# A change to a kernel

A Trainium2 kernel in raw Bass. Each change is traced through the code before it is run; then its result is given, and at the end why.

## The inputs

From the reference program:

~~~python
kernel_name = 'mk_adaln_ffn_d1_seqx_r8_6dcb56'
~~~

The reference program's inputs, by name, type and shape:

~~~text
x: float32 [16, 128, 256]
cond_2048: float32 [16, 256]
L0_cond_ada_w: float32 [256, 1536]
L0_cond_ada_b: float32 [1536]
L0_cond_qkv_w: float32 [256, 6144]
L0_cond_qkv_b: float32 [6144]
L0_cond_out_w: float32 [2048, 256]
L0_cond_out_b: float32 [256]
L0_cond_ffn_w1: float32 [256, 1024]
L0_cond_ffn_b1: float32 [1024]
L0_cond_ffn_w2: float32 [1024, 256]
L0_cond_ffn_b2: float32 [256]
L0_ffn_router_w: float32 [16, 256]
L0_ffn_w_gate: float32 [16, 256, 176]
L0_ffn_w_up: float32 [16, 256, 176]
L0_ffn_w_down: float32 [16, 176, 256]
L0_ffn_sh_gate: float32 [256, 704]
L0_ffn_sh_up: float32 [256, 704]
L0_ffn_sh_down: float32 [704, 256]
L0_ffn_sh_gate_w: float32 [256, 1]
~~~

## The kernel

This version passes the check below. Parts that the changes do not touch are left out, as marked.

~~~python
import concourse.bass as bass
from concourse import mybir
from contextlib import ExitStack
B, T, D = 16, 128, 256
H, DH = 16, 128
MLP = 1024
E, TOPK, I_MOE, I_SH = 16, 4, 176, 704
P = 128
KD = D // P
N = 512
TG = B * T // N
BG = N // T
HG = 2
NHG = H // HG
UNITS = NHG * TG
BODY = 2 * TG
SCALE = DH ** -0.5
LN_EPS = 1e-6
# ... lines 19 to 35 left out
BLOCKS = TOPK * ROWS // P + E - 1
RING = 8
Y_RING = 8
EARLY = 11
LOW_V = (0, 1, 2, 3, 4, 6, 9, 10, 12, 13, 14, 15)
LOW_P = (EARLY, 5, 7, 8)
HIGH_ORDER = (EARLY, 0, 1, 2, 3, 4, 6, 5, 7, 8, 9, 10, 12, 13, 14, 15)
LATE_LOADS = 10
HS_ROWS = (E + 1) * ROWS
PAY = 3 * TOPK
# ... lines 46 to 52 stand in the diff
TABLE = 80
def adaln_moe_kernel(nc, x, xT, condT, ada_w, bias, bqk, bv, wqkv, wo, w1, w2, router, shw_in, we_in, table, ident, out):
    f32 = mybir.dt.float32
    f32r = mybir.dt.float32r
    i32 = mybir.dt.int32
    ALU = mybir.AluOpType
    ACT = mybir.ActivationFunctionType
# ... lines 60 to 68 left out
    h_kept = nc.dram_tensor("h_kept", (TG - FRONT_G, P, KD * N), f32).ap()
    with ExitStack() as ctx:
        first_byte = (nc.sbuf_base + 31) // 32 * 32
        def at(name, first, cols, dt=f32):
            return nc.alloc_sbuf_tensor_at(name, [P, cols], dt, offset=first_byte + 4 * first)
        def sem(name):
            return ctx.enter_context(nc.semaphore(name))
# ... lines 76 to 88 left out
        tok_b_area = at("tok_b", 9728, (TG - FRONT_G) * 2 * KD * N, f32r)
        tok_b_raw = at("tok_b_raw", 9728, (TG - FRONT_G) * 2 * KD * N)
# ... lines 91 to 93 left out
        R = E * 2 * EW
        acc_area = at("acc", R, 4096)
        hid_area = at("hid_area", R + 4096, 4096, f32r)
# ... lines 97 to 114 left out
        hid_hl = hid_area[:, :].rearrange("p (r s n) -> p r s n", r=4, s=2)
        hid_late = hid_b_area[:, :].rearrange("p (r s n) -> p r s n", r=2, s=2)
        wqkv_hl = arena_a[:, 0:6144].rearrange("p (r s k n) -> p r s k n", r=2, s=2, k=KD)
        wo_hl = x2_area[:, 2048:4096].rearrange("p (r s h n) -> p r s h n", r=2, s=2, h=HG)
        o_hl = hid_area[:, 0:2048].rearrange("p (s h n) -> p s h n", s=2, h=HG)
# ... lines 120 to 123 left out
        bv_sb = sb("bv_sb", [P, 2, HG * DH])
        bqk_sb = sb("bqk_sb", [P, 2, 2 * HG])
# ... lines 126 to 129 left out
        id_sb = sb("id_sb", [P, P])
        stats = sb("stats", [P, BG, 6])
        mv = sb("mv", [P, 2, BG, 2])
        veps = sb("veps", [P, 2, BG])
        rstd = sb("rstd", [P, 2, BG])
        fixed = sb("fixed", [P, 8])
        mhalf, ones = fixed[:, 0:BG], fixed[:, BG:BG + 1]
        rmax = sb("rmax", [P, 2, BG])
        negm = sb("negm", [P, 2, BG])
        rsum = sb("rsum", [P, 2, BG])
# ... lines 140 to 145 stand in the diff
        dest = sb("dest", [P, BLOCKS], i32)
        block_we = sb("block_we", [P, BLOCKS], i32)
        block_row = sb("block_row", [P, BLOCKS], i32)
        ada_w_sb = acc[:, :, 0:1536]
        def slot(where, first, d=D):
            return where[:, first:first + 1024].rearrange("p (b d) -> p b d", d=d)
        x_in = [slot(work1, 1024), slot(work1, 3072)]
        xhat1 = [slot(work2, 2048), slot(work2, 3072)]
        mod1 = [slot(work2, 1024, N), slot(raw, 2048, N)]
        raw_qkv = [raw[:, r * 2048:r * 2048 + 1536].rearrange("p (k n) -> p k n", k=KD) for r in range(2)]
        raw_o = [raw[:, r * 2048 + 1536:r * 2048 + 2048].rearrange("p (h n) -> p h n", h=HG) for r in range(2)]
        qT = work1[:, 0:2048].rearrange("p (r h n) -> p r h n", r=2, h=HG)
        kT = work1[:, 2048:4096].rearrange("p (r h n) -> p r h n", r=2, h=HG)
# ... lines 159 to 163 left out
        x_turned, xhat2, mod2 = slot(raw, 0, N), slot(raw, 1024), slot(raw, 2048, N)
        yT = [slot(raw, 3072, N), slot(work1, 0, N)]
        hT, part, gel = slot(work1, 1024, N), slot(work1, 2048, N), slot(work1, 3072, N)
        def gelu_of(g, c):
            return bank[c % 2][:, :] if g == 0 else gel[:, c % 2]
        route_at = [0]
        def routed(many, n):
            first = route_at[0]
            route_at[0] += many * n
            return work2[:, first:first + many * n].rearrange("p (b e) -> p b e", b=many)
# ... lines 174 to 187 left out
        taken, blocks_of, ends, jump, done, past = (routed(1, E)[:, 0] for _ in range(6))
        be, brow, first_row = (routed(1, 8)[:, 0, 0:1] for _ in range(3))
        route_at[0] = block_limit = max(route_at[0], 2912)
        bslot = routed(1, TABLE)[:, 0]
        spread = hid_area[:, 2048:2048 + 2 * TABLE].rearrange("p (s n) -> p s n", s=2)
        assert route_at[0] <= 4096 and small_at[0] <= (nc.sbuf_usable_end - first_byte) // 4
        def const_of(first, many):
            return const[:, first:first + many]
        block_at = [0]
        def blocks_own(many, n):
            first = block_at[0]
            block_at[0] += many * n
            return [work2[:, first + n * r:first + n * (r + 1)] for r in range(many)]
# ... lines 201 to 204 left out
        hT_b = hid_area[:, 2048:3072].rearrange("p (r s n) -> p r s n", r=2, s=2)
        hidT_b = hid_area[:, 3072:4096].rearrange("p (r s n) -> p r s n", r=2, s=2)
# ... lines 207 to 223 left out
        def late_part(n, raw_of):
            what, c = LATE[n]
            many = KD * N
# ... lines 227 to 230 left out
            if raw_of:
                return tok_b_raw[:, (2 * c + 1) * many:(2 * c + 2) * many]
            return tok_b_area[:, 2 * c * many:(2 * c + 1) * many], tok_b_area[:, (2 * c + 1) * many:(2 * c + 2) * many]
        def expert(e, s):
            return wE_flat[:, (2 * e + s) * EW:(2 * e + s + 1) * EW]
        bank = [ctx.enter_context(nc.psum_tensor(f"bank{i}", [P, N], f32)) for i in range(8)]
        PROJ, SC_BANK, PT, OB, OP = bank[0:2], bank[2:4], bank[4], bank[5], bank[6:8]
        GATE, UP, DOWN = bank[0:2], bank[2:4], bank[6:8]
        LOGITS, POS, H_OUT = bank[4], bank[5], [bank[2:4], bank[2:4], bank[2:4], bank[6:8]]
        HT_B, GU_B, HIDT_B, Y_B = bank[4:6], bank[0:2], bank[2:4], bank[6:8]
        TURN1 = [bank[2:4], bank[4:6], bank[6:8], bank[4:6]]
        s_const_loaded = sem("s_const_loaded")
# ... lines 243 to 245 left out
        s_heads_loaded = [sem("s_heads_loaded_0"), sem("s_heads_loaded_1")]
# ... lines 247 to 256 left out
        s_pool_step = sem("s_pool_step")
# ... lines 258 to 261 left out
        s_ada = sem("s_ada")
        s_var = sem("s_var")
        s_rstd = sem("s_rstd")
        s_xhat = sem("s_xhat")
        s_xhat_turned = sem("s_xhat_turned")
        s_mod0 = sem("s_mod0")
# ... lines 268 to 275 stand in the diff
        s_proj = sem("s_proj")
        s_qk_kept = sem("s_qk_kept")
        s_v_kept = sem("s_v_kept")
        s_scores = sem("s_scores")
        s_negmax = sem("s_negmax")
        s_exp = sem("s_exp")
# ... lines 282 to 309 left out
        s_zeros = sem("s_zeros")
# ... lines 311 to 347 left out
        def flat(ap):
            dims = " ".join("abcd"[:len(ap.shape) - 1])
            return ap.rearrange(f"p {dims} -> p ({dims})")
        def halve(eng, hi, lo, whole, done, own):
            eng.tensor_tensor(hi, whole, ones[:, 0:1].to_broadcast(whole.shape), ALU.mult).then_inc(s_pool_step, 1)
            eng.wait_ge(s_pool_step, own)
            eng.tensor_tensor(lo, whole, hi.bitcast(f32), ALU.subtract).then_inc(done, 1)
        def split(eng, halves, whole, done, own):
            halve(eng, flat(halves[:, 0]), flat(halves[:, 1]), flat(whole), done, own)
# ... lines 357 to 360 left out
            return UP[r][:, :] if rows == P else GATE[r][0:rows, :]
        SUMS = (0, 0, 4, 4, 4, 3, 2, 4, 4, 4, 3, 0)
        def pair_of(i):
            return (i + (i >= FRONT)) % 2
        @block.sync
        def _(sp):
# ... lines 367 to 378 stand in the diff
                    sp.dma_start(raw_qkv[r], wqkv[hg]).then_inc(s_heads_loaded[r], 16)
                    sp.dma_start(raw_o[r], wo[hg]).then_inc(s_heads_loaded[r], 16)
                sp.dma_start(bqk_sb[:, r], bqk[hg]).then_inc(s_heads_loaded[r], 16)
                sp.dma_start(bv_sb[:, r], bv[hg].to_broadcast([P, HG * DH])).then_inc(s_heads_loaded[r], 16)
            load_heads(0, 0)
            load_x(1)
            sp.dma_start(ada_w_sb[:, :, 512:1536], ada_w[:, :, 512:1536]).then_inc(s_ada_w_loaded[1], 16)
            for g in range(2, TG):
                sp.wait_ge(s_xhat, g - 1)
                load_x(g)
            sp.wait_ge(s_zeros, 1)
            sp.wait_ge(s_ada_mm, 2)
            sp.dma_start(acc_tok, h_even[:, 0:D].unsqueeze(1).to_broadcast([P, B, D])).then_inc(s_acc_cleared, 16)
            sp.wait_ge(s_mod_low, KD * TG)
            load_heads(1, 1)
            sp.dma_start(router_sb[:, :, :], router).then_inc(s_router_loaded, 16)
            with sp.Fori(1, NHG // 2) as it:
                for r in range(2):
                    sp.wait_ge(s_wo_split, 2 * it + (r - 1))
                    sp.wait_ge(s_v_kept, 16 * it + (8 * r - 8))
                    load_heads(2 * it + r, r)
            sp.wait_ge(s_wo_split, NHG)
# ... lines 401 to 422 left out
            def keep_rows(g):
                sp.wait_ge(s_h, KD * (g + 1))
                sp.dma_start(h_kept[g - FRONT_G], flat(hT)).then_inc(s_kept, 16)
# ... lines 426 to 459 left out
            for n in range(TOPK):
# ... lines 461 to 463 left out
                for m in range(2):
                    some = slice(B // 2 * m, B // 2 * (m + 1))
                    sp.dma_start(y4[:, n, some], ys_all[TOPK - 1 - n][:, some]).then_inc(s_y4_loaded[2 * n + m], 16)
            for q in range(B // 2):
                sp.wait_ge(s_summed, B // 2 * (TOPK - 1) + q + 1)
                each = 1 if q >= B // 2 - BG // 2 else 2
                for t in range(2 * q, 2 * q + 2, each):
                    sp.wait_ge(s_sh_kept, t + each)
                    sp.dma_start(out_all[:, t:t + each], acc_tok[:, t:t + each]).then_inc(s_stored[q % 2], 16)
            for r, stored in enumerate(s_stored):
                many = sum(2 if q >= B // 2 - BG // 2 else 1 for q in range(r, B // 2, 2))
# ... lines 475 to 480 stand in the diff
            pool.memset(mhalf[:, :], -0.5).then_inc(s_pool_step, 1)
            pool.memset(ones[:, :], 1.0).then_inc(s_pool_step, 1)
            own = 2
            def inverse_root(g, r, own):
                pool.wait_ge(s_var, g + 1)
                pool.tensor_scalar(veps[:, r], mv[:, r, :, 1], LN_EPS, None, ALU.add).then_inc(s_pool_step, 1)
# ... lines 487 to 500 stand in the diff
            own += 2
            with pool.Fori(1, NHG // 2) as it:
                for r in range(2):
                    pool.wait_ge(s_heads_loaded[r], 64 * it + 64)
                    pool.wait_ge(s_proj, 48 * it + (24 * r - 24))
                    split(pool, wqkv_hl[:, r], raw_qkv[r], s_wqkv_split, 4 * it + (own - 4 + 2 * r + 1))
                    pool.wait_ge(s_outproj, 16 * it + (8 * r - 8))
                    split(pool, wo_hl[:, r], raw_o[r], s_wo_split, 4 * it + (own - 4 + 2 * r + 2))
            own += 4 * (NHG // 2 - 1)
            pool.wait_ge(s_w1_loaded, 16)
            split(pool, w1_hl, raw_w1, s_w12_split, own + 1)
            pool.wait_ge(s_w2_loaded, 16)
            split(pool, w2_hl, raw_w2, s_w12_split, own + 2)
# ... lines 514 to 528 left out
            def low_expert(e):
                pool.wait_ge(s_we_high, HIGH_ORDER.index(e) + 1)
                hi, lo, whole = expert(e, 0), expert(e, 1), we_raw[e][:, :]
                pool.tensor_tensor(lo, whole, hi.bitcast(f32), ALU.subtract).then_inc(s_we_split_p, 1)
# ... lines 533 to 538 left out
            own = inverse_root(TG, 0, own)
            own = split_shared(0, 2, own)
            own = inverse_root(TG + 1, 1, own)
            own = split_shared(2, SC, own)
            own = inverse_root(TG + 2, 0, own)
# ... lines 544 to 546 left out
            own = inverse_root(TG + 3, 1, own)
# ... lines 548 to 559 left out
        def _(act):
# ... lines 561 to 567 left out
            def modulate1(g):
# ... lines 569 to 572 left out
                if g >= 2:
                    act.wait_ge(s_mod_low, KD * (g - 1))
                modulate(g, TURN1[g], mod1[g % 2], SCALE1, SHIFT1)
            def high1(g, c):
                act.wait_ge(s_mod0 if c == 0 else s_mod1, g + 1)
                nc.scalar.activation(tok_hl[:, g, 0, c], mod1[g % 2][:, c], ACT.Copy).then_inc(s_mod_high, 1)
            def project(it, j, tile):
                act.wait_ge(s_proj, n_of(it, j, 6, tile + 1))
                dst = (qT if tile < HG else kT)[:, j % 2, tile % HG]
                r = (j % BODY) // TG
                nc.scalar.activation(dst, PROJ[tile % 2][:, :], ACT.Identity,
                                     bias=bqk_sb[:, r, tile:tile + 1]).then_inc(s_qk_kept, 1)
            def attend(it, j, more, between=None, scored=None):
                for m in range(2):
# ... lines 587 to 594 left out
                    if more:
                        project(it, j + 1, m)
                for m in range(2):
                    act.wait_ge(s_probs_turned, n_of(it, j, 2, m + 1))
                    nc.scalar.activation(probsT[:, m], PT[:, :].rearrange("p (i n) -> p i n", i=4), ACT.Copy)\
                        .then_inc(s_probsT_kept, 1)
                    if more:
                        project(it, j + 1, 2 + m)
                    if between:
                        between(m)
                    act.wait_ge(s_attended, n_of(it, j, 2, m + 1))
# ... lines 606 to 628 stand in the diff
            modulate1(3)
            attend(0, 0, True, None, lambda m: high1(3, m))
            with act.Fori(0, NHG // 2 - 1) as it:
                for j in range(1, BODY + 1):
                    if j == TG - 1:
                        act.wait_ge(s_heads_loaded[1], 64 * it + 64)
                    if j == BODY - 1:
                        act.wait_ge(s_heads_loaded[0], 64 * it + 128)
                    attend(it, j, True)
            def high_expert(e):
                n = HIGH_ORDER.index(e)
                act.wait_ge(s_we_loaded[n % LATE_LOADS], 16 * (n // LATE_LOADS + 1))
                nc.scalar.activation(expert(e, 0), we_raw[e][:, :], ACT.Copy).then_inc(s_we_high, 1)
            def second_norm(g):
                act.wait_ge(s_xhat_turned, TG + g + 1)
                if g >= 1:
                    act.wait_ge(s_mod_low, KD * (TG + g))
                modulate(g, bank[6:8] if g == 0 else bank[2:4], mod2, SCALE2, SHIFT2)
            def second_high(g):
                act.wait_ge(s_mod0, TG + g + 1)
                nc.scalar.activation(x2_hl[:, g % 2, 0, 0], mod2[:, 0], ACT.Copy).then_inc(s_mod_high, 1)
                act.wait_ge(s_mod1, TG + g + 1)
                nc.scalar.activation(x2_hl[:, g % 2, 0, 1], mod2[:, 1], ACT.Copy).then_inc(s_mod_high, 1)
            def high_h(g):
                for c in range(KD):
                    act.wait_ge(s_h, KD * g + c + 1)
                    nc.scalar.activation(tok_hl[:, g, 0, c], hT[:, c], ACT.Copy).then_inc(s_h_high, 1)
# ... lines 656 to 659 left out
            def keep_h(r):
# ... lines 661 to 665 left out
                for m in range(2):
                    nc.scalar.activation(h_tok[r % 2][:, 2 * m:2 * m + 2, 0:D],
                                         H_OUT[r][m][:, :].rearrange("p (b d) -> p b d", b=2), ACT.Copy).then_inc(s_h_kept, 1)
# ... lines 669 to 673 left out
            for j in range(1, BODY):
                if j == TG - 1:
                    act.wait_ge(s_heads_loaded[1], 64 * NHG // 2)
                attend(NHG // 2 - 1, j, j < BODY - 1, norm_of_first if j == BODY - 2 else None)
            for g in range(TG):
                if g == 1:
                    high_expert(EARLY)
                for c in range(F1):
# ... lines 682 to 685 left out
                    nc.scalar.activation(gelu_of(g, c), bank[c % 2][:, :], ACT.Gelu,
                                         bias=bias_sb[:, B1 + c:B1 + c + 1]).then_inc(s_gelu, 1)
                    act.wait_ge(s_gelu, k + 1)
                    nc.scalar.activation(hid_hl[:, (c + 2) % 4, 0], gelu_of(g, c), ACT.Copy).then_inc(s_ff_high, 1)
# ... lines 690 to 700 left out
            def late_high(n):
# ... lines 702 to 706 left out
                nc.scalar.activation(late_part(n, False)[0], late_part(n, True), ACT.Copy).then_inc(s_late_high, 1)
# ... lines 708 to 714 left out
            def shared_high(i):
# ... lines 716 to 720 left out
                nc.scalar.activation(sh_hid[i >= FRONT][0:rows, r, 0], gated(i, rows), ACT.Copy)\
                    .then_inc(s_hidden_high, 1)
            def high_hT(i):
# ... lines 724 to 726 left out
                nc.scalar.activation(hT_b[:, i % 2, 0], HT_B[i % 2][:, 0:D], ACT.Copy).then_inc(s_hT_high, 1)
# ... lines 728 to 732 left out
            def high_hidT(i):
# ... lines 734 to 736 left out
                nc.scalar.activation(hidT_b[0:MAIN, i % 2, 0, 0:P], HIDT_B[i % 2][0:MAIN, 0:P], ACT.Copy)
                nc.scalar.activation(hidT_b[0:REST, i % 2, 0, P:2 * P], HIDT_B[i % 2][0:REST, P:2 * P], ACT.Copy)\
                    .then_inc(s_hidT_high, 1)
            def keep_y(i):
# ... lines 741 to 744 left out
                nc.scalar.activation(y_blk[i % Y_RING], Y_B[i % 2][:, 0:D], ACT.Copy,
# ... lines 746 to 793 left out
        def _(dve):
            own = 0
            def modulation(first, many, own):
                wide = nc.vector.tensor_tensor(
                    ada_sb[:, first:first + many],
                    bank[6 + first // 4 % 2][:, 0:many * B].rearrange("p (c b) -> p c b", b=B),
                    bias_sb[:, ADA_B + first:ADA_B + first + many].unsqueeze(2).to_broadcast([P, many, B]), ALU.add)
# ... lines 801 to 803 left out
                nc.vector.tensor_scalar(ada_sb[:, c:c + KD], ada_sb[:, c:c + KD], 1.0, None, ALU.add)\
# ... lines 805 to 810 left out
            def statistics(source, r, own):
                for b in range(BG):
                    nc.vector.bn_stats(out=stats[:, b], in_=source(b)).then_inc(s_vector_step, 1)
                dve.wait_ge(s_vector_step, own + BG)
                for b in range(BG):
                    last = nc.vector.bn_aggr(out=mv[:, r, b], in_=stats[:, b])
                last.then_inc(s_var, 1)
                return own + BG
            def normalise(g, source, target, r):
                dve.wait_ge(s_rstd, g + 1)
                for b in range(BG):
                    last = nc.vector.tensor_scalar(target[:, b], source(b), mv[:, r, b, 0:1], rstd[:, r, b:b + 1],
                                                   ALU.subtract, ALU.mult)
                last.then_inc(s_xhat, 1)
            def low_half(target, whole, high):
# ... lines 826 to 834 stand in the diff
                normalise(g, lambda b: x_in[g % 2][:, b], xhat1[g % 2], g % 2)
            def modulate_slice(g, turned, target, scale, shift):
                for b in range(BG):
                    at = BG * g + b
                    last = nc.vector.tensor_scalar(target[:, 1, b * T:b * T + T], turned[1][:, b * T:b * T + T],
                                                   ada_sb[:, scale + 1, at:at + 1], ada_sb[:, shift + 1, at:at + 1],
                                                   ALU.mult, ALU.add)
# ... lines 842 to 845 left out
            def low1(g):
                for c in range(KD):
                    dve.wait_ge(s_mod_high, KD * g + c + 1)
                    low_half(tok_hl[:, g, 1, c], mod1[g % 2][:, c], tok_hl[:, g, 0, c])\
                        .then_inc(s_mod_low, 1)
            own = statistics1(0, own)
            normalise1(0)
# ... lines 853 to 864 stand in the diff
            modulate1(1)
            normalise1(2)
            low1(1)
            own = statistics1(3, own)
            dve.wait_ge(s_ada_mm, 2)
            own = modulation(4, 8, own)
# ... lines 871 to 885 left out
            def add_projection(it, j):
                g = j % TG
                for m in range(KD):
                    dve.wait_ge(s_outproj, n_of(it, j, 2, m + 1))
                    here = acc[:, m, N * g:N * g + N]
                    nc.vector.tensor_tensor(here, OP[m][:, :], here, ALU.add).then_inc(s_acc_added, 1)
            def project_v(it, j, tile):
                dve.wait_ge(s_proj, n_of(it, j, 6, 4 + tile + 1))
                r = (j % BODY) // TG
                nc.vector.tensor_tensor(v_sb[:, j % 2, 2 * tile:2 * tile + 2],
                                        PROJ[tile][:, :].rearrange("p (b n) -> p b n", b=2),
                                        bv_sb[:, r].unsqueeze(1).to_broadcast([P, 2, HG * DH]), ALU.add)\
                    .then_inc(s_v_kept, 1)
            def low_o(it, j, m):
                dve.wait_ge(s_o_high, n_of(it, j, 2, m + 1))
                low_half(o_hl[:, 1, :, 256 * m:256 * m + 256], OB[:, :].rearrange("p (h n) -> p h n", h=HG),
# ... lines 902 to 909 left out
            dve.wait_ge(s_heads_loaded[0], 64)
# ... lines 911 to 917 left out
            with dve.Fori(0, NHG // 2 - 1) as it:
                for j in range(BODY):
                    if j == TG - 1:
                        dve.wait_ge(s_heads_loaded[1], 64 * it + 64)
                    if j == BODY - 1:
                        dve.wait_ge(s_heads_loaded[0], 64 * it + 128)
# ... lines 924 to 928 left out
            def gated_attention(g):
                if g >= 2:
                    dve.wait_ge(s_h, KD * (g - 1))
                for c in range(KD):
                    nc.vector.scalar_tensor_tensor(out=by_batch(yT[g % 2][:, c]),
                                                   in0=by_batch(acc[:, c, N * g:N * g + N]),
                                                   scalar=bias_sb[:, OUT_B + c:OUT_B + c + 1], in1=ada_of(GATE1 + c, g),
                                                   op0=ALU.add, op1=ALU.mult).then_inc(s_gated, 1)
            def residual(g):
                dve.wait_ge(s_gated, KD * (g + 1))
                dve.wait_ge(s_x2_loaded, 16 * (g + 1))
                for c in range(KD):
                    nc.vector.tensor_tensor(yT[g % 2][:, c], x_turned[:, c], yT[g % 2][:, c], ALU.add).then_inc(s_y, 1)
            def source(g):
                return lambda b: bank[(6 if g == 0 else 4) + b // 2][:, D * (b % 2):D * (b % 2) + D]
            def statistics2(g, own):
                dve.wait_ge(s_y_turned, g + 1)
                return statistics(source(g), g % 2, own)
            def normalise2(g):
                normalise(TG + g, source(g), xhat2, g % 2)
            def modulate2(g):
                dve.wait_ge(s_xhat_turned, TG + g + 1)
                modulate_slice(g, bank[6:8] if g == 0 else bank[2:4], mod2, SCALE2, SHIFT2)
            def low2(g):
                for c in range(KD):
                    dve.wait_ge(s_mod_high, KD * (TG + g) + c + 1)
                    low_half(x2_hl[:, g % 2, 1, c], mod2[:, c], x2_hl[:, g % 2, 0, c]).then_inc(s_mod_low, 1)
            it = NHG // 2 - 1
            for j in range(BODY - 3):
                if j == TG - 1:
                    dve.wait_ge(s_heads_loaded[1], 64 * NHG // 2)
# ... lines 960 to 1002 left out
            def shift_logits(r, own):
                dve.wait_ge(s_logits_kept, r + 1)
                own = step(nc.vector.tensor_reduce(small(0), logits[:, :, 0:E], AX.X, ALU.max), own)
                nc.vector.tensor_tensor(shifted, logits[:, :, 0:E], along(small(0)), ALU.subtract).then_inc(s_shifted, 1)
                return own
            def probabilities(r, own):
                dve.wait_ge(s_router_exp, r + 1)
                nc.vector.tensor_reduce(small(1), expd[:, :, 0:E], AX.X, ALU.add).then_inc(s_vector_step, 1)
                own = step(nc.vector.tensor_scalar(small(6), expd[:, :, E], 1.0, None, ALU.add), own + 1)
# ... lines 1012 to 1014 left out
            def largest(own):
# ... lines 1016 to 1018 left out
                own = step(nc.vector.tensor_reduce(small(3), top[:, :, 0:TOPK], AX.X, ALU.add), own)
# ... lines 1020 to 1035 left out
            def slots(r, own):
                some = slice(BG * r, BG * r + BG)
# ... lines 1038 to 1040 left out
                own = step(nc.vector.scalar_tensor_tensor(
                    out=key, in0=POS[:, 0:BG * E].rearrange("p (b e) -> p b e", b=BG), scalar=1.0,
                    in1=taken.unsqueeze(1).to_broadcast([P, BG, E]), op0=ALU.add, op1=ALU.add), own)
                nc.vector.tensor_tensor(taken, POS[:, BG * E:BG * E + E], taken, ALU.add).then_inc(s_vector_step, 1)
# ... lines 1045 to 1049 left out
                nc.vector.tensor_scalar(slot_of[:, some], top2[:, :, 0:TOPK], -1.0, None, ALU.add).then_inc(s_vector_step, 1)
                own = step(nc.vector.tensor_tensor(match, key.unsqueeze(2).to_broadcast(four),
                                                   top2[:, :, 0:TOPK].unsqueeze(3).to_broadcast(four), ALU.is_equal), own + 1)
                own = step(nc.vector.tensor_tensor(match, match, comb[:, some, 0:E].unsqueeze(2).to_broadcast(four),
# ... lines 1054 to 1057 left out
                nc.vector.tensor_copy(h_tok[r % 2][:, :, D + TOPK:D + 2 * TOPK],
                                      const_of(C_DEST, B * TOPK).rearrange("p (b k) -> p b k", k=TOPK)[:, some])\
                    .then_inc(s_vector_step, 1)
                nc.vector.tensor_reduce(h_tok[r % 2][:, :, D + 2 * TOPK:HROW], match, AX.X, ALU.add).then_inc(s_slots, 1)
                return own + 2
            def make_h(g, own):
                dve.wait_ge(s_ff_down, g + 1)
                for c in range(KD):
                    nc.vector.scalar_tensor_tensor(out=by_batch(part[:, c]), in0=by_batch(DOWN[c][:, :]),
                                                   scalar=bias_sb[:, B2 + c:B2 + c + 1], in1=ada_of(GATE2 + c, g),
                                                   op0=ALU.add, op1=ALU.mult).then_inc(s_vector_step, 1)
# ... lines 1069 to 1073 left out
                for c in range(KD):
                    dve.wait_ge(s_vector_step, own + c + 1)
                    nc.vector.tensor_tensor(hT[:, c], part[:, c], yT[g % 2][:, c], ALU.add).then_inc(s_h, 1)
                return own + KD
            def low_h(g):
                for c in range(KD):
                    dve.wait_ge(s_h_high, KD * g + c + 1)
                    low_half(tok_hl[:, g, 1, c], hT[:, c], tok_hl[:, g, 0, c]).then_inc(s_h_low, 1)
            def add_last(m):
                dve.wait_ge(s_outproj, KD * (UNITS - 1) + m + 1)
                here = acc[:, m, N * (TG - 1):N * TG]
                nc.vector.tensor_tensor(here, OP[m][:, :], here, ALU.add).then_inc(s_acc_added, 1)
            for g in range(TG):
                if g >= 1:
                    own = make_h(g - 1, own)
                for c in range(F1):
# ... lines 1090 to 1092 left out
                    low_half(hid_hl[:, (c + 2) % 4, 1], gelu_of(g, c), hid_hl[:, (c + 2) % 4, 0]).then_inc(s_ff_low, 1)
# ... lines 1094 to 1137 left out
            def shared_low(i):
# ... lines 1139 to 1143 left out
                low_half(low, gated(i, rows), hid[0:rows, r, 0]).then_inc(s_hidden_low, 1)
            def keep_shared(g):
# ... lines 1146 to 1151 left out
                for b in range(BG):
# ... lines 1153 to 1155 left out
                    nc.vector.scalar_tensor_tensor(out=acc_tok[:, t], in0=DOWN[b // 2][:, D * (b % 2):D * (b % 2) + D],
                                                   scalar=comb[:, t, E:EG], in1=acc_tok[:, t], op0=ALU.mult,
                                                   op1=ALU.add).then_inc(s_sh_kept, 1)
            def ranges(own):
                base, ramp = const_of(C_BASE, E), const_of(C_RAMP, E)
                own = step(nc.vector.tensor_tensor(taken, taken, base, ALU.subtract), own)
                own = step(nc.vector.tensor_tensor(over, taken.unsqueeze(2).to_broadcast([P, E, E]),
                                                   ramp.unsqueeze(1).to_broadcast([P, E, E]), ALU.is_gt), own)
                own = step(nc.vector.tensor_reduce(blocks_of, over, AX.X, ALU.add), own)
                own = step(nc.vector.tensor_scalar(blocks_of, blocks_of, 1.0, None, ALU.max), own)
                nc.vector.tensor_tensor_scan(out=ends, data0=const_of(C_ONES, E), data1=blocks_of, initial=0.0,
                                             op0=ALU.mult, op1=ALU.add).then_inc(s_vector_step, 1)
                nc.vector.tensor_scalar(jump, blocks_of, -float(P), float(ROWS), ALU.mult, ALU.add).then_inc(s_vector_step, 1)
                return own + 2
            def blocks(own):
                dve.wait_ge(s_vector_step, own)
                own = step(nc.vector.tensor_scalar(done, ends, const_of(C_ROW, 1), None, ALU.is_le), own)
                nc.vector.tensor_reduce(be, done, AX.X, ALU.add).then_inc(s_vector_step, 1)
                own = step(nc.vector.tensor_tensor(past, done, jump, ALU.mult), own + 1)
                own = step(nc.vector.tensor_reduce(brow, past, AX.X, ALU.add), own)
                nc.vector.tensor_scalar(spread[:, 0], id_sb[:, 0:TABLE], be, None, ALU.mult).then_inc(s_vector_step, 1)
                own = step(nc.vector.tensor_tensor(first_row, brow, const_of(C_FIRST, 1), ALU.add), own + 1)
                nc.vector.tensor_scalar(spread[:, 1], id_sb[:, 0:TABLE], first_row, None, ALU.mult).then_inc(s_table, 1)
                return own
            def blocks_by_row():
                dve.wait_ge(s_positions, TG + 1)
                nc.vector.tensor_scalar(bslot, POS[:, TABLE:2 * TABLE], const_of(C_SLOT, 1), None, ALU.add)
                nc.vector.tensor_scalar(block_we[:, :], POS[:, 0:BLOCKS], float(E - 1), float(2 * EW), ALU.min, ALU.mult)
                nc.vector.tensor_copy(block_row[:, :], POS[:, TABLE:TABLE + BLOCKS]).then_inc(s_table, 1)
            def low_hT(i):
                dve.wait_ge(s_hT_high, i + 1)
                low_half(hT_b[:, i % 2, 1], HT_B[i % 2][:, 0:D], hT_b[:, i % 2, 0]).then_inc(s_hT_low, 1)
# ... lines 1188 to 1192 left out
            def low_hidT(i):
                dve.wait_ge(s_hidT_high, i + 1)
                low_half(hidT_b[0:MAIN, i % 2, 1, 0:P], HIDT_B[i % 2][0:MAIN, 0:P], hidT_b[0:MAIN, i % 2, 0, 0:P])
                low_half(hidT_b[REST:2 * REST, i % 2, 0, P:2 * P], HIDT_B[i % 2][0:REST, P:2 * P],
                         hidT_b[0:REST, i % 2, 0, P:2 * P]).then_inc(s_hidT_low, 1)
            def destinations(n, own):
                first = DESTS * n
                many = min(DESTS, BLOCKS - first)
                for i in range(first, first + many):
# ... lines 1202 to 1204 left out
                rows = work2[:, first % RING * HROW:(first % RING + many) * HROW].rearrange("p (i d) -> p i d", i=many)
                eq = eq_b[:, 0:many * TOPK].rearrange("p (i k) -> p i k", i=many)
                both = part_b[:, 0:2 * many * TOPK].rearrange("p (i h k) -> p i h k", i=many, h=2)
                sums = sum_b[n % 2][:, 0:2 * many].rearrange("p (i h) -> p i h", i=many)
                own = step(nc.vector.tensor_tensor(eq, rows[:, :, D:D + TOPK],
                                                   bslot[:, first:first + many].unsqueeze(2).to_broadcast([P, many, TOPK]),
# ... lines 1211 to 1215 left out
                own = step(nc.vector.tensor_reduce(sums, both, AX.X, ALU.add), own + 2)
                nc.vector.tensor_scalar(dest[:, first:first + many], sums[:, :, 0], float(FAR), None, ALU.add).then_inc(s_dest, 1)
                return own
            def low_expert(e):
                dve.wait_ge(s_we_high, HIGH_ORDER.index(e) + 1)
                low_half(expert(e, 1), we_raw[e][:, :], expert(e, 0)).then_inc(s_we_split_v, 1)
            def low_expert_half(e, m):
                dve.wait_ge(s_we_high, HIGH_ORDER.index(e) + 1)
                part = slice(EW // 2 * m, EW // 2 * (m + 1))
                ins = low_half(expert(e, 1)[:, part], we_raw[e][:, part], expert(e, 0)[:, part])
                if m == 1:
                    ins.then_inc(s_we_split_v, 1)
            def late_low(n):
                dve.wait_ge(s_late_high, n + 1)
                hi, lo = late_part(n, False)
                low_half(lo, late_part(n, True), hi).then_inc(s_late_split, 1)
# ... lines 1232 to 1276 left out
            def add_result(a):
# ... lines 1278 to 1284 left out
                nc.vector.tensor_tensor(here, here, y4[:, n, 2 * q:2 * q + 2], ALU.add).then_inc(s_summed, 1)
# ... lines 1286 to 1302 left out
        def _(pe):
# ... lines 1304 to 1308 left out
            def modulation(first, many):
                pe.wait_ge(s_ada_w_loaded[min(first, 1)], 16)
                for c in range(first, first + many):
                    for k in range(KD):
                        last = nc.tensor.matmul(bank[6 + first // 4 % 2][:, B * (c - first):B * (c - first + 1)],
# ... lines 1314 to 1316 left out
            def turn_tokens(source, target):
                for c in range(KD):
                    for b in range(BG):
                        last = nc.tensor.transpose(target[c][:, T * b:T * b + T], source(b, c), id_sb[:, :])
                return last
            def turn1(g):
                pe.wait_ge(s_xhat, g + 1)
                if g == 2:
                    pe.wait_ge(s_ada, 2)
                if g == 3:
                    pe.wait_ge(s_mod0, 2)
                    pe.wait_ge(s_mod1, 2)
                if g == 0:
                    for c in range(KD):
                        for b in range(BG):
                            last = nc.tensor.transpose(TURN1[0][c][:, T * b:T * b + T], xhat1[0][:, b, c * P:c * P + P],
                                                       id_sb[:, :])
                        last.then_inc(s_turned_first if c == 0 else s_xhat_turned, 1)
                    return
                turn_tokens(lambda b, c: xhat1[g % 2][:, b, c * P:c * P + P], TURN1[g]).then_inc(s_xhat_turned, 1)
            def first_projection():
                order = [(k, s, m) for s, m in PARTS[0:2] for k in range(KD)] + [(k, 1, 0) for k in range(KD)]
                for n, (k, s, m) in enumerate(order):
                    if n < KD:
# ... lines 1341 to 1347 stand in the diff
                                            start=n == 0, stop=n == len(order) - 1)
                last.then_inc(s_proj, 1)
            def project(it, j, tile):
                g, r = j % TG, (j % BODY) // TG
# ... lines 1352 to 1357 stand in the diff
                else:
                    pe.wait_ge(s_qk_kept, n_of(it, j, 4, tile - 1))
                if tile < 4:
                    for k in range(KD):
                        last = exact(PROJ[tile % 2][:, :],
                                     lambda s: wqkv_hl[:, r, s, k, tile * DH:tile * DH + DH],
                                     lambda s: tok_hl[:, g, s, k], k == 0, k == KD - 1)
                else:
                    for b in range(2):
                        col = T * (2 * (tile - 4) + b)
                        for k in range(KD):
                            last = exact(PROJ[tile % 2][:, HG * DH * b:HG * DH * (b + 1)],
                                         lambda s: tok_hl[:, g, s, k, col:col + T],
                                         lambda s: wqkv_hl[:, r, s, k, 2 * HG * DH:3 * HG * DH], k == 0, k == KD - 1)
                last.then_inc(s_proj, 1)
            def scores(it, j, m):
# ... lines 1374 to 1377 left out
                for b in range(2):
                    for h in range(HG):
                        i, col = HG * b + h, T * (2 * m + b)
# ... lines 1381 to 1383 left out
            def turn_probs(it, j, m):
# ... lines 1385 to 1387 left out
                for i in range(4):
                    last = nc.tensor.transpose(PT[:, i * T:i * T + T], probs[:, m, i], id_sb[:, :])
                last.then_inc(s_probs_turned, 1)
            def values(it, j, m):
# ... lines 1392 to 1396 left out
                for b in range(2):
                    for h in range(HG):
                        col = (2 * h + b) * T
                        last = nc.tensor.matmul(OB[:, col:col + T], v_sb[:, j % 2, 2 * m + b, h * DH:h * DH + DH],
                                                probsT[:, m, HG * b + h], start=True, stop=True)
                last.then_inc(s_attended, 1)
            def output(it, j):
                g, r = j % TG, (j % BODY) // TG
                if g == 0:
                    pe.wait_ge(s_wo_split, (BODY // TG) * it + (j // TG + 1))
                pe.wait_ge(s_o_low, n_of(it, j, 2, 2))
                for c in range(KD):
                    if not (isinstance(it, int) and it == 0 and j == 0):
                        pe.wait_ge(s_acc_added, n_of(it, j, 2, c - 1) if c else n_of(it, j, 2, -1))
                    for h in range(HG):
                        last = exact(OP[c][:, :], lambda s: wo_hl[:, r, s, h, c * P:c * P + P],
                                     lambda s: o_hl[:, s, h, :], h == 0, h == HG - 1)
                    last.then_inc(s_outproj, 1)
            def first_half(it, j, more):
                scores(it, j, 0)
                if more:
                    project(it, j + 1, 0)
                scores(it, j, 1)
            def second_half(it, j, more, early=None, late=None):
                if more:
                    project(it, j + 1, 1)
# ... lines 1423 to 1425 left out
                if more:
                    project(it, j + 1, 2)
                values(it, j, 0)
                if late:
                    late(0)
                if more:
                    project(it, j + 1, 3)
                turn_probs(it, j, 1)
                if more:
                    project(it, j + 1, 4)
# ... lines 1436 to 1458 stand in the diff
            project(0, 1, 0)
            scores(0, 0, 1)
            pe.wait_ge(s_mod0, TG)
            pe.wait_ge(s_mod1, TG)
            second_half(0, 0, True)
            scores(0, 1, 0)
            pe.wait_ge(s_mod_low, KD * 3)
            project(0, 2, 0)
            scores(0, 1, 1)
            output(0, 0)
            pe.wait_ge(s_mod_low, KD * TG)
# ... lines 1470 to 1474 left out
            def turn_y(g):
# ... lines 1476 to 1482 left out
                for b in range(BG):
                    for c in range(KD):
                        col = D * (b % 2) + P * c
                        last = nc.tensor.transpose(bank[(6 if g == 0 else 4) + b // 2][:, col:col + P],
                                                   yT[g % 2][:, c, T * b:T * b + T], id_sb[:, :])
                last.then_inc(s_y_turned, 1)
            def turn_h(r):
# ... lines 1490 to 1493 left out
                for b in range(BG):
                    for c in range(KD):
                        col = D * (b % 2) + P * c
                        last = nc.tensor.transpose(H_OUT[r][b // 2][:, col:col + P], hT[:, c, T * b:T * b + T], id_sb[:, :])
                last.then_inc(s_h_turned, 1)
            def positions(r):
# ... lines 1500 to 1504 left out
                many = (BG + 1) * E
                nc.tensor.matmul(POS[:, 0:many], upper_r[:, :], flat(chosen[:, BG:2 * BG + 1]), start=True, stop=False)
                for d in range(1, BG + 1):
                    last = nc.tensor.matmul(POS[:, 0:many], ones_r[:, :], flat(chosen[:, BG - d:2 * BG + 1 - d]),
                                            start=False, stop=d == BG)
                last.then_inc(s_positions, 1)
            def turn_xhat(g):
                pe.wait_ge(s_xhat, TG + g + 1)
# ... lines 1513 to 1520 left out
                turn_tokens(lambda b, c: xhat2[:, b, c * P:c * P + P], bank[6:8] if g == 0 else bank[2:4])\
# ... lines 1522 to 1530 left out
            pe.wait_ge(s_xhat, TG + 1)
# ... lines 1532 to 1545 left out
            def up(g, c):
                k = F1 * g + c
                if c == 0:
                    pe.wait_ge(s_mod_low, KD * (TG + g + 1))
# ... lines 1550 to 1553 left out
                for s in range(KD):
                    last = exact(bank[c % 2][:, :], lambda i: w1_hl[:, i, s, c * P:c * P + P],
# ... lines 1556 to 1637 left out
            def blocks_to_all():
                pe.wait_ge(s_table, 1)
                pe.wait_ge(s_slots, TG)
                nc.tensor.matmul(POS[:, 0:2 * TABLE], ones_r[:, :], flat(spread), start=True, stop=True).then_inc(s_positions, 1)
# ... lines 1642 to 1645 left out
            def turn_block(i):
# ... lines 1647 to 1651 left out
                for k in range(KD):
                    last = nc.tensor.transpose(HT_B[i % 2][:, P * k:P * k + P], h_blk[i % RING][:, P * k:P * k + P], id_sb[:, :])
# ... lines 1654 to 1673 left out
            def turn_hidden(i):
# ... lines 1675 to 1677 left out
                nc.tensor.transpose(HIDT_B[i % 2][0:MAIN, 0:P], hid_b[i % 2][:, 0:MAIN], id_sb[:, :])
                nc.tensor.transpose(HIDT_B[i % 2][0:REST, P:2 * P], hid_b[i % 2][:, MAIN:I_MOE], id_sb[:, :])\
# ... lines 1680 to 1727 left out
def kernel(x, cond_2048, L0_cond_ada_w, L0_cond_ada_b, L0_cond_qkv_w, L0_cond_qkv_b, L0_cond_out_w, L0_cond_out_b,
# ... lines 1729 to 1740 left out
    qkv = a(L0_cond_qkv_w).reshape(KD, P, 3, NHG, HG * DH).transpose(3, 1, 0, 2, 4)
    qkv_b = a(L0_cond_qkv_b).reshape(3, NHG, HG, DH)
    sh_gate, sh_up, sh_dn = (a(v) for v in (L0_ffn_sh_gate, L0_ffn_sh_up, L0_ffn_sh_down))
    chunks = []
    for c in range(SC):
        rows = slice(P * c, min(P * c + P, I_SH))
        many = rows.stop - rows.start
        both = np.stack([by_slice(sh_gate[:, rows]), by_slice(sh_up[:, rows])], 2).reshape(P, KD * 2 * many)
        dn = np.zeros((P, D), np.float32)
        dn[0:many] = sh_dn[rows]
        if many < P:
            dn[many:2 * many] = sh_dn[rows]
# ... lines 1753 to 1771 left out
    ins = {
        "x": a(x).reshape(B * T, D),
        "xT": a(x).reshape(TG, N, KD, P).transpose(0, 3, 2, 1),
# ... lines 1775 to 1778 left out
        "bqk": qkv_b[0:2].transpose(1, 3, 0, 2).reshape(NHG, DH, 2 * HG),
        "bv": qkv_b[2].reshape(NHG, 1, HG * DH),
        "wqkv": qkv.reshape(NHG, P, KD, 3 * HG * DH),
# ... lines 1782 to 1800 left out
~~~

## The check

Each version is built for the chip and then run in the instruction-level simulator with its race detector on. The run must end, and the outputs must be finite and agree with the reference within bounds. A version can fail by a data race, a semaphore race, a deadlock, NaN or inf, wrong values, a read of memory that it has not written, or a refusal by the build. The simulator fills memory that was never written with NaN and refuses most reads of bytes that still belong to an earlier tile. The race detector takes semaphore waits and drains, with what follows from them, as order. Queue order serves between TensorE's matmuls and transposes, except in the row-tile case below; on another engine it does not order a compute instruction's write after an earlier compute instruction's read, whatever the distance. It also counts as data races, when nothing orders them, two engines on one PSUM bank and 32-partition quadrant, reads included; two matmuls from different row tiles of one tiling mode into one bank and quadrant; and two Pool instructions in which different Q7 cores both read or both write the same 16 partitions, the cores being counted from each operand's start partition. A wait on an engine's compute instruction covers its earlier compute instructions. Most reads of SBUF or PSUM bytes last written under another tensor's name are refused, padding included.

## Change 1, to the kernel above

~~~diff
--- before.py
+++ after.py
@@ -46,7 +46,8 @@
 HROW = D + PAY
 FAR = 16384
 DESTS = 4
-WARM = 24
+WARM = 11
+FILL = 5
 C_UPPER, C_DEST, C_RAMP, C_BASE, C_ONES = 0, 128, 192, 208, 224
 C_SLOT, C_ROW, C_FIRST = 240, 241, 242
 C_COLS = 248
@@ -140,6 +141,7 @@
         rinv = sb("rinv", [P, 2, BG])
         upper_r = sb("upper_r", [P, P], f32r)
         ones_r = sb("ones_r", [P, P], f32r)
+        warm_r = hid_area[:, 2048:2048 + N]
         chosen = sb("chosen", [P, 2 * BG + 1, E], f32r)
         comb = sb("comb", [P, B, EG])
         slot_of = sb("slot_of", [P, B, TOPK], i32)
@@ -268,8 +270,10 @@
         s_mod1 = sem("s_mod1")
         s_mod_high = sem("s_mod_high")
         s_mod_low = sem("s_mod_low")
-        s_wqkv0_loaded = sem("s_wqkv0_loaded")
+        s_wqkv0_loaded = [sem(f"s_wqkv0_loaded_{i}") for i in range(3)]
         s_wqkv0_high = sem("s_wqkv0_high")
+        s_wqkv0_low = sem("s_wqkv0_low")
+        s_warm = sem("s_warm")
         s_wqkv_split = sem("s_wqkv_split")
         s_wo_split = sem("s_wo_split")
         s_w12_split = sem("s_w12_split")
@@ -367,12 +371,14 @@
             def load_x(g):
                 sp.dma_start(x_in[g % 2], x_tok_view[g]).then_inc(s_x_loaded[g % 2], 16)
             load_x(0)
-            sp.dma_start(id_sb[:, :], ident).then_inc(s_const_loaded, 16)
             sp.dma_start(cond_sb[:, :, :], condT).then_inc(s_const_loaded, 16)
             sp.dma_start(bias_sb[:, :], bias).then_inc(s_const_loaded, 16)
+            sp.dma_start(id_sb[:, :], ident).then_inc(s_const_loaded, 16)
             def load_heads(hg, r):
                 if isinstance(hg, int) and hg == 0:
-                    sp.dma_start(raw_qkv[r], wqkv[hg]).then_inc(s_wqkv0_loaded, 16)
+                    for i in range(3):
+                        some = slice(HG * DH * i, HG * DH * (i + 1))
+                        sp.dma_start(raw_qkv[r][:, :, some], wqkv[hg][:, :, some]).then_inc(s_wqkv0_loaded[i], 16)
                     for h in range(HG):
                         sp.dma_start(raw_o[r][:, h], wo[hg][:, h]).then_inc(s_heads_loaded[r], 16)
                 else:
@@ -475,6 +481,7 @@
                 sp.wait_ge(stored, 16 * many)
         @block.gpsimd
         def _(pool):
+            pool.memset(warm_r.bitcast(f32), 1.0).then_inc(s_warm, 1)
             pool.memset(h_even[:, 0:HROW], 0.0).then_inc(s_zeros, 1)
             pool.memset(chosen[:, :, :].bitcast(f32), 0.0).then_inc(s_zeros, 1)
             pool.memset(ones_r[:, :].bitcast(f32), 1.0).then_inc(s_zeros, 1)
@@ -487,14 +494,10 @@
                 pool.wait_ge(s_pool_step, own + 1)
                 pool.tensor_tensor(rstd[:, r], veps[:, r], mhalf[:, :], ALU.pow).then_inc(s_rstd, 1)
                 return own + 1
-            for g in range(TG):
-                if g >= 2:
-                    pool.wait_ge(s_xhat, g - 1)
-                own = inverse_root(g, g % 2, own)
-                if g == 0:
-                    pool.wait_ge(s_heads_loaded[0], 64)
-                    split(pool, wo_hl[:, 0], raw_o[0], s_wo_split, own + 1)
-                    own += 1
+            pool.wait_ge(s_mod_low, KD)
+            pool.wait_ge(s_heads_loaded[0], 64)
+            split(pool, wo_hl[:, 0], raw_o[0], s_wo_split, own + 1)
+            own += 1
             pool.wait_ge(s_heads_loaded[1], 64)
             split(pool, wqkv_hl[:, 1], raw_qkv[1], s_wqkv_split, own + 1)
             split(pool, wo_hl[:, 1], raw_o[1], s_wo_split, own + 2)
@@ -606,23 +609,28 @@
                     nc.scalar.activation(o_hl[:, 0, :, 256 * m:256 * m + 256],
                                          OB[:, :].rearrange("p (h n) -> p h n", h=HG), ACT.Copy).then_inc(s_o_high, 1)
             act.dma_start(ada_w_sb[:, :, 0:512], ada_w[:, :, 0:512]).then_inc(s_ada_w_loaded[0], 16)
-            act.wait_ge(s_wqkv0_loaded, 16)
-            nc.scalar.activation(flat(wqkv_hl[:, 0, 0]), flat(raw_qkv[0]), ACT.Copy).then_inc(s_wqkv0_high, 1)
+            def high_wqkv0(i):
+                some = slice(HG * DH * i, HG * DH * (i + 1))
+                act.wait_ge(s_wqkv0_loaded[i], 16)
+                nc.scalar.activation(wqkv_hl[:, 0, 0, :, some], raw_qkv[0][:, :, some], ACT.Copy).then_inc(s_wqkv0_high, 1)
+            high_wqkv0(0)
             act.wait_ge(s_ada, 1)
             modulate1(0)
             high1(0, 0)
+            high_wqkv0(1)
             high1(0, 1)
+            high_wqkv0(2)
             act.wait_ge(s_heads_loaded[0], 64)
             project(0, 0, 0)
             project(0, 0, 1)
+            project(0, 0, 2)
             modulate1(1)
             act.wait_ge(s_zeros, 3)
             act.dma_start(hs.rearrange("(p r) d -> p r d", p=P),
                           h_even[:, 0:HROW].unsqueeze(1).to_broadcast([P, HS_ROWS // P, HROW])).then_inc(s_zeroed, 16)
-            project(0, 0, 2)
+            project(0, 0, 3)
             high1(1, 0)
             high1(1, 1)
-            project(0, 0, 3)
             modulate1(2)
             high1(2, 0)
             high1(2, 1)
@@ -826,9 +834,10 @@
                 return nc.vector.tensor_tensor(target, whole, high.bitcast(f32), ALU.subtract)
             def statistics1(g, own):
                 dve.wait_ge(s_x_loaded[g % 2], 16 * (g // 2 + 1))
-                if g >= 2:
-                    dve.wait_ge(s_rstd, g - 1)
-                return statistics(lambda b: x_in[g % 2][:, b], g % 2, own)
+                own = statistics(lambda b: x_in[g % 2][:, b], g % 2, own)
+                dve.wait_ge(s_var, g + 1)
+                nc.vector.tensor_scalar(rstd[:, g % 2], mv[:, g % 2, :, 1], LN_EPS, None, ALU.add).then_inc(s_rstd, 1)
+                return own
             def normalise1(g):
                 if g >= 2:
                     dve.wait_ge(s_xhat_turned, g - 1)
@@ -853,12 +862,16 @@
             dve.wait_ge(s_const_loaded, 48)
             dve.wait_ge(s_ada_mm, 1)
             own = modulation(0, 4, own)
-            dve.wait_ge(s_wqkv0_high, 1)
-            nc.vector.tensor_tensor(flat(wqkv_hl[:, 0, 1]), flat(raw_qkv[0]), flat(wqkv_hl[:, 0, 0]).bitcast(f32),
-                                    ALU.subtract).then_inc(s_wqkv_split, 1)
+            def low_wqkv0(i, done):
+                some = slice(HG * DH * i, HG * DH * (i + 1))
+                dve.wait_ge(s_wqkv0_high, i + 1)
+                low_half(wqkv_hl[:, 0, 1, :, some], raw_qkv[0][:, :, some], wqkv_hl[:, 0, 0, :, some]).then_inc(done, 1)
+            low_wqkv0(0, s_wqkv0_low)
             dve.wait_ge(s_ada, 1)
             modulate1(0)
             low1(0)
+            low_wqkv0(1, s_wqkv0_low)
+            low_wqkv0(2, s_wqkv_split)
             own = statistics1(1, own)
             normalise1(1)
             own = statistics1(2, own)
@@ -1341,7 +1354,7 @@
                         pe.wait_ge(s_mod_high, k + 1)
                         pe.wait_ge(s_wqkv0_high, 1)
                     if n == KD:
-                        pe.wait_ge(s_wqkv_split, 1)
+                        pe.wait_ge(s_wqkv0_low, 1)
                     if s == 1:
                         pe.wait_ge(s_mod_low, k + 1)
                     last = nc.tensor.matmul(PROJ[0][:, :], wqkv_hl[:, 0, m, k, 0:DH], tok_hl[:, 0, s, k],
@@ -1352,6 +1365,10 @@
                 if g == 0 and tile == 0:
                     pe.wait_ge(s_wqkv_split, (BODY // TG) * it + (j // TG + 1))
                 first = isinstance(it, int) and it == 0 and j == 0
+                if first and tile == HG:
+                    pe.wait_ge(s_wqkv0_low, 2)
+                if first and tile == 2 * HG:
+                    pe.wait_ge(s_wqkv_split, 1)
                 if tile < 2:
                     if not first:
                         pe.wait_ge(s_v_kept, n_of(it, j, 2, tile - 1))
@@ -1436,23 +1453,24 @@
                 values(it, j, 1)
                 if more:
                     project(it, j + 1, 5)
-            pe.wait_ge(s_zeros, 3)
-            for _ in range(WARM):
-                nc.tensor.matmul(bank[0][:, 0:P], ones_r[:, :], ones_r[:, :], start=True, stop=True)
+            def keep_busy(many):
+                for _ in range(many):
+                    nc.tensor.matmul(bank[1][:, :], warm_r[:, 0:P], warm_r, start=True, stop=True)
+            pe.wait_ge(s_warm, 1)
+            keep_busy(WARM)
             pe.wait_ge(s_const_loaded, 48)
             modulation(0, 4)
             turn1(0)
+            keep_busy(FILL)
             for tile in range(6):
                 if tile == 0:
                     first_projection()
                 else:
                     project(0, 0, tile)
-                if tile == 1:
+                if tile == 3:
                     turn1(1)
-                if tile == 3:
                     modulation(4, 8)
-                if tile == 4:
-                    turn1(2)
+            turn1(2)
             turn1(3)
             scores(0, 0, 0)
             pe.wait_ge(s_mod_low, KD * 2)
~~~

### Trace

1. The hunks, in order.
 - Constants: WARM goes from 24 to 11, and FILL = 5 is new.
 - `warm_r = hid_area[:, 2048:2560]`, f32r.
 - Semaphores: `s_wqkv0_loaded` becomes three, and `s_wqkv0_low` and `s_warm` are new.
 - SP: `id_sb` loads after `cond_sb` and `bias_sb`, and the first wqkv load is cut in three by columns.
 - Pool: a memset of `warm_r` comes first. The loop of `inverse_root` over TG goes, and the first wo split now follows `s_mod_low >= KD`.
 - ACT: the high half of wqkv in three parts, and projections reordered.
 - DVE: `statistics1` writes `rstd` itself, and the low half of wqkv is in three parts.
 - PE: finer waits in `first_projection` and `project`, `keep_busy` on bank 1, and `turn1(1)` and `turn1(2)` moved.

2. Warm operand. Is it written before it is read? Pool's `memset(warm_r.bitcast(f32), 1.0).then_inc(s_warm, 1)` writes columns 2048..2559 of `hid_area`, and PE's `wait_ge(s_warm, 1)` precedes `keep_busy(WARM)`. Both go through `hid_area`. The output is 512 fp32, which is one 2 KiB bank. `o_hl` stays in columns 0..2047. The next printed users of the upper half come after the attention loop, far behind these matmuls in PE's chain. What else overlays this address early is in left-out lines.

3. Bank 1. `keep_busy(FILL)` stands before tile 0, and `project(0, 0, 1)` then writes `PROJ[1]`, bank 1, with a fresh group. Only PE touches it until ACT's `project(0,0,1)`, which waits `s_proj` 2. The Trainium skill's PSUM page says matmuls start and complete in program order, so the warm writes cannot land late.

4. The removed `pe.wait_ge(s_zeros, 3)` on PE. Is `ones_r` still ordered before `positions`? ACT waits `s_zeros` 3 before `project(0, 0, 3)`, which makes `s_qk_kept` 4, and PE's tile 5 waits `s_qk_kept >= 4`. Order reaches PE by that path.

5. Three-part wqkv. Part i covers columns 256i..256i+255: q, k and v. Tiles 0 and 1 read q, tiles 2 and 3 read k, tiles 4 and 5 read v.
 - High parts: `s_wqkv0_high` reaches 1, 2, 3, and DVE waits i + 1.
 - Low parts: q gives `s_wqkv0_low` 1, k gives 2, v gives `s_wqkv_split` 1.
 - PE waits low 1 at n == KD, low 2 at tile 2, split 1 at tile 4.
 - Each low wait also implies its high part, since DVE waited on it.
 - `s_wqkv_split` still gets one increment for head group 0, so later counts hold.
 - `s_heads_loaded[0]` still totals 64: two wo, bqk, bv.

6. Does the new PE order deadlock? Tile 2 waits `s_qk_kept` 1, tile 3 waits 2, tile 4 waits 3, tile 5 waits 4. ACT does projections 0, 1, 2 before `modulate1(1)`, so tiles 0 to 3 never need `turn1(1)` first. Then `turn1(1)` needs `s_xhat` 2, which DVE produces after `low_wqkv0(2)`. `modulate1(1)` follows, ACT's projection 3 follows that, and tile 5 passes. `turn1(2)` waits `s_xhat` 3 and `s_ada` 2. DVE's `modulation(4, 8)` waits `s_ada_mm` 2, which PE issued inside tile 3. `low1(1)` needs high1(1, ·), which is behind projection 3 and thus behind tile 3 only. No cycle in the printed lines.

7. Reuse of `mv` and `rstd` on DVE. Trip g = 2 rewrites slot 0, read by `normalise1(0)`. PE's `turn1(0)` waits `s_xhat` 1, ACT's high halves of g = 0 come after it, and DVE's `low1(0)` waits `s_mod_high`. For g = 3, slot 1: `low1(1)` waits `s_mod_high` 4, which depends on `turn1(1)` and so on `s_xhat` 2. Both writes are ordered. Own reads: `dve.wait_ge(s_var, g + 1)` precedes the new instruction, and `normalise` waits `s_rstd` g + 1. `s_rstd` is 4 after the four trips, and Pool's second-norm increments come only after `s_var` 5, so the counts agree.

8. Pool after the removed loop. `own` stays 2, and the four increments of `s_pool_step` leave with their four counts, so `split(..., own + 1)` waits 3, which is two memsets plus the first high half. The loop also held `wait_ge(s_pool_step, own + 1)`, which covered the memset of `ones` before `halve` reads it. Now no printed wait on 2 stands before that read, and neither `s_mod_low` nor `s_heads_loaded` depends on that memset. Is it a race? Memset and read are on the same 128 partitions, and by the Trainium skill's GPSIMD page each core starts instruction N+1 when it has finished its own share of N; the hazard named there is across cores. How the detector takes a read after a same-core write is not settled by the rules, so this stays a possible fault.

9. Does the new `rstd` hold the right value? The removed path was `veps = var + LN_EPS`, then `tensor_tensor(rstd, veps, mhalf, ALU.pow)` with mhalf = -0.5. The replacement is `tensor_scalar(rstd[:, g % 2], mv[:, g % 2, :, 1], LN_EPS, None, ALU.add)`: one operation, no second operand, no power.

10. Is the root taken elsewhere? `normalise` computes `(source - mean) * rstd` with `ALU.subtract, ALU.mult` and no power. Nothing between writes `rstd`. So xhat1 = (x - mean)(var + 1e-6) where (x - mean)(var + 1e-6)^-0.5 is meant. At var = 1.1 the factor is 1.1 instead of 0.953, about 15 % off; at 0.9 it is 0.9 against 1.054. Only var = 1 agrees. All four groups pass through it, while the second norm keeps the Pool power.

11. Consequence: q, k and v scale wrongly per token, attention changes, and h feeds the router, whose top-4 choice can flip. Values remain finite. The range of inputs and the bound are not printed, but a token-dependent error of this size enters on every schedule.

12. Weighing: the missing power is certain on every schedule, while the unwaited read of `ones` on Pool is only possible. If the detector counted the latter, a data race would be met first. The forecast is wrong values.

Verdict before the run: it gives wrong values (chance of passing: 4 in 100).

### Result

The version failed with a data race.

~~~text
RaceCondition: Single-core race (core 0)
READ(fixed_98) without proper synchronization with prior op WRITE(fixed_98) which is Pool instruction #10, but this READ is only synchronized with Pool instructions through #5.
Prior Instruction I-1581 :  PL Memset out=[dt.float32@fixed_98_set+4:[[8, 128], [1, 1]]] mode=Const constant=1065353216  update:S[s_pool_step]++1
Current Instruction I-1584 :  PL TensorTensor wait:S[s_heads_loaded_0]>=64 out=[dt.float32r@x2_area_52_set+2048:[[4096, 128], [1, 512]]] in=[dt.float32@raw_50_set+1536:[[4096, 128], [1, 512]], dt.float32@fixed_98_set+4:[[8, 128], [0, 512]]] op=AluOpType.mult  update:S[s_pool_step]++1
~~~

## Trying a fix

Step 8: WRITE(fixed_98), Pool instruction #10, is the `ones` memset I-1581; I-1584, `halve`'s first multiply, is synchronized through #5 only. A wait for `own`, 2, before `split` restores the lost order. Steps 9 and 10 name the other lost piece, the power -0.5 in `statistics1`.

~~~diff
--- before.py
+++ after.py
@@ -495,4 +495,5 @@
                 pool.tensor_tensor(rstd[:, r], veps[:, r], mhalf[:, :], ALU.pow).then_inc(s_rstd, 1)
                 return own + 1
+            pool.wait_ge(s_pool_step, own)
             pool.wait_ge(s_mod_low, KD)
             pool.wait_ge(s_heads_loaded[0], 64)
@@ -837,5 +838,5 @@
                 own = statistics(lambda b: x_in[g % 2][:, b], g % 2, own)
                 dve.wait_ge(s_var, g + 1)
-                nc.vector.tensor_scalar(rstd[:, g % 2], mv[:, g % 2, :, 1], LN_EPS, None, ALU.add).then_inc(s_rstd, 1)
+                nc.vector.tensor_scalar(rstd[:, g % 2], mv[:, g % 2, :, 1], LN_EPS, -0.5, ALU.add, ALU.pow).then_inc(s_rstd, 1)
                 return own
             def normalise1(g):
~~~

The two memsets raise `s_pool_step` to 2 and every later increment follows the new wait, so it neither deadlocks nor races. `rstd` becomes (var + LN_EPS)^-0.5 in one instruction, with `s_rstd` still gaining one per group. The new risks are the Vector engine's `ALU.pow`, not used in the printed Vector code, and an overlay of `warm_r` in left-out lines. Both look smaller than the two faults now closed, so a pass is likely. Chance of passing: 85 in 100.

The patched version was refused by the build.

~~~text
DOES NOT COMPILE: (TensorScalarPtr: I-4398)Source Kernel "kernel:"File "kernel.py",line 840 [INTERNAL_ERROR] [NCC_IXCG864] ISA check failed
 6# 0x000055FF3618E59B in bin/walrus_driver
[cut]
~~~

### A second try, on top of the first

The first try's added root fell short. The build stopped at line 840, TensorScalarPtr I-4398, with NCC_IXCG864, ISA check failed. Counting from the hunk header 834, plus the line added on Pool, that is the `rstd` instruction of `statistics1`, where the first try put `ALU.add` with `ALU.pow`. The cut message names no operand, but the pair with the power is what the try added. The race was not tested again. A repair can take the root where the kernel already builds it: Pool's `inverse_root`, whose `tensor_tensor` uses `mhalf`. The four calls return, with their `s_xhat` and `s_rstd` waits for slot reuse. The wo split stays behind `s_mod_low`, after the four roots. In the first root the wait for `own + 1`, 3, covers both memsets, so it replaces the first try's wait.

~~~diff
--- before.py
+++ after.py
@@ -495,5 +495,8 @@
                 pool.tensor_tensor(rstd[:, r], veps[:, r], mhalf[:, :], ALU.pow).then_inc(s_rstd, 1)
                 return own + 1
-            pool.wait_ge(s_pool_step, own)
+            for g in range(TG):
+                if g >= 2:
+                    pool.wait_ge(s_xhat, g - 1)
+                own = inverse_root(g, g % 2, own)
             pool.wait_ge(s_mod_low, KD)
             pool.wait_ge(s_heads_loaded[0], 64)
@@ -836,8 +839,7 @@
             def statistics1(g, own):
                 dve.wait_ge(s_x_loaded[g % 2], 16 * (g // 2 + 1))
-                own = statistics(lambda b: x_in[g % 2][:, b], g % 2, own)
-                dve.wait_ge(s_var, g + 1)
-                nc.vector.tensor_scalar(rstd[:, g % 2], mv[:, g % 2, :, 1], LN_EPS, -0.5, ALU.add, ALU.pow).then_inc(s_rstd, 1)
-                return own
+                if g >= 2:
+                    dve.wait_ge(s_rstd, g - 1)
+                return statistics(lambda b: x_in[g % 2][:, b], g % 2, own)
             def normalise1(g):
                 if g >= 2:
~~~

Every opcode is again one the passing kernel used, and `s_rstd` still reaches 4. Pool's `own` goes 2, 6, 7, as before the change. The roots wait only on `s_var` and `s_xhat`, which need no wo split in the printed lines; the split is first needed in PE's `output(0, 0)`, after `turn1(3)`, so no cycle appears. What remains is a fault in the rest of the change that the race hid, such as an overlay of `warm_r`. Chance of passing: 84 in 100.

The patched version passed the check.

The pass bears out restoring Pool's root; the patched version was not run on a chip. It cures the race with a real wait but gives up `rstd` on the Vector engine. "Pool's `own` goes 2, 6, 7, as before the change" is false: it was 2, 3, 4, then 7. "The roots wait only on `s_var` and `s_xhat`" omits `s_pool_step`. The kept `s_mod_low` wait is already implied by `s_var` 2. The first try's wait was never simulated.

## Why change 1 failed

The deciding rule is the check's: semaphore waits and drains give order, and queue order serves between TensorE's matmuls and transposes, except in the row-tile case. Before the change, `pool.wait_ge(s_pool_step, own + 1)` in the first `inverse_root` stood before the split and protected the read of `ones`. The wait inside `halve` comes after its first read.

For a chip this is unclear. The Trainium skill's GPSIMD page names stale reads across Q7 cores; here both operands start at partition 0, so each core reads what it wrote.

The trace in hindsight. Step 8 found the exact pair and the lost wait, then closed with "How the detector takes a read after a same-core write is not settled by the rules". The check settles it: waits and drains count as order, queue order serves "between TensorE's matmuls and transposes, except in the row-tile case", and no exemption is given for one Q7 core. The printed `halve` also waits on `s_pool_step` between writing `hi` and reading it on the same engine.

Step 12 therefore ranked a certain race as merely possible. It noted that a counted race would be met first, yet forecast wrong values.

Steps 9 and 10 hold by the code: `rstd` received var + `LN_EPS` with no power. No run shows that the error exceeds the bound, because the race came first and the patched version has the power back. The refused build shows that adding the missing power to `tensor_scalar` on the Vector engine was not available in the form tried, with `ALU.add` and `ALU.pow` together.

To carry over. When a block is removed from an engine other than TensorE, list every earlier write that its semaphore waits covered, and check that each later read of those bytes is still ordered after the write by a wait or a drain, directly or through what follows from one; the engine's queue order does not count as order for this detector.
